# A change to a kernel

A Trainium2 kernel in Tile for eight cores. Each change is traced through the code before it is run; then its result is given, and at the end why.

## The inputs

From the reference program:

~~~python
kernel_name = 'mk_adaln_d1_jaxref_r8_4a8789'
_drawn_inputs = setup_float32
def setup_float32(seed: int=0):
    np.random.seed(seed)
    _w = jnp.asarray
    def _L0_attn_setup():
        import jax, jax.numpy as jnp
        import numpy as np
        N_HEAD = 16
        key = jax.random.key(0)
        k1, k2, k3 = jax.random.split(key, 3)
        B, T, C = (4, 256, 256)
        x = jax.random.normal(k1, (B, T, C), dtype=jnp.float32)
        w_attn = jax.random.normal(k2, (C, 3 * C), dtype=jnp.float32) * (1.0 / np.sqrt(C))
        b_attn = jnp.zeros((3 * C,), dtype=jnp.float32)
        w_proj = jax.random.normal(k3, (C, C), dtype=jnp.float32) * (1.0 / np.sqrt(C))
        b_proj = jnp.zeros((C,), dtype=jnp.float32)
        return {'x': x, 'w_attn': w_attn, 'b_attn': b_attn, 'w_proj': w_proj, 'b_proj': b_proj}
    _L0_attn_in = _L0_attn_setup()
    def _L0_ffn_setup():
        import jax, jax.numpy as jnp
        import numpy as np
        GROUP_SIZE = 64
        def ternary_quant(w_fp32, g=GROUP_SIZE):
            w = w_fp32.astype(jnp.bfloat16)
            w_g = w.reshape(-1, g)
            scale = jnp.clip(jnp.mean(jnp.abs(w_g), axis=-1, keepdims=True), 1e-08, None)
            q = jnp.clip(jnp.round(w_g / scale), -1, 1)
            w_hat = (q * scale).reshape(w.shape)
            return w + jax.lax.stop_gradient(w_hat - w)
        def rms_norm(x):
            eps = jnp.finfo(x.dtype).eps.astype(jnp.float32)
            xf = x.astype(jnp.float32)
            inv = jax.lax.rsqrt(jnp.mean(xf * xf, axis=-1, keepdims=True) + eps)
            return (xf * inv).astype(x.dtype)
        key = jax.random.key(0)
        k1, k2, k3 = jax.random.split(key, 3)
        B, S, D = (2, 256, 256)
        H = 4 * D
        x = jax.random.normal(k1, (B, S, D), dtype=jnp.float32).astype(jnp.bfloat16)
        w_gate_up = jax.random.normal(k2, (2 * H, D), dtype=jnp.float32) * 0.02
        w_proj = jax.random.normal(k3, (D, H), dtype=jnp.float32) * 0.02
        return {'x': x, 'w_gate_up': w_gate_up, 'w_proj': w_proj}
    _L0_ffn_in = _L0_ffn_setup()
    _L0_c = _w((lambda *s: np.random.randn(*s).astype(np.float32) * 0.05)(4, 256))
    _L0_wmod = _w((lambda *s: np.random.randn(*s).astype(np.float32) * 0.05)(256, 6 * 256) * 256 ** (-0.5))
    _d = {'L0_attn_x': _L0_attn_in['x'], 'L0_attn_w_attn': _L0_attn_in['w_attn'], 'L0_attn_b_attn': _L0_attn_in['b_attn'], 'L0_attn_w_proj': _L0_attn_in['w_proj'], 'L0_attn_b_proj': _L0_attn_in['b_proj'], 'L0_ffn_w_gate_up': _L0_ffn_in['w_gate_up'], 'L0_ffn_w_proj': _L0_ffn_in['w_proj'], 'L0_c': _L0_c, 'L0_wmod': _L0_wmod}
    _x0 = _d['L0_attn_x']
    _d['L0_attn_x'] = jax.random.normal(jax.random.fold_in(jax.random.key(0), 1), (4, 256, 256), dtype=_x0.dtype)
    del _x0
    return _d
def setup_float32(seed=0):
    import zlib
    import numpy as np
    out = dict(_drawn_inputs(seed))
    spreads = {'L0_attn_b_attn': (0.0, 0.293), 'L0_attn_b_proj': (0.0, 0.303)}
    factors = {}
    for name, (base, spread) in spreads.items():
        noise = np.random.default_rng([zlib.crc32(name.encode()), seed]).standard_normal(out[name].shape)
        drawn = base * np.exp(spread * noise) if base else spread * noise
        out[name] = jnp.asarray(drawn.astype(out[name].dtype))
    for name, factor in factors.items():
        out[name] = (out[name] * factor).astype(out[name].dtype)
    return out
def setup_inputs():
    return {k: jnp.asarray(v).astype(jnp.bfloat16) for k, v in setup_float32(0).items()}
~~~

## The kernel

This version passes the check below.

~~~python
from contextlib import ExitStack
import numpy as np
import concourse.bass as bass
from concourse import mybir
BF = mybir.dt.bfloat16
F32 = mybir.dt.float32
ACT = mybir.ActivationFunctionType
ALU = mybir.AluOpType
AX = mybir.AxisListType
ET = mybir.EngineType
NEG = -1.0e30
MAGIC = 12582912.0
def input_shard_spec():
    b = ("core_a", "core_b")
    r = ("core_a", "core_b", "hbm")
    return {
        "L0_attn_x": (b, None, None),
        "L0_c": (b, None),
        "L0_ffn_w_gate_up": (r, None),
        "L0_ffn_w_proj": (None, r),
    }
def _consts():
    import ml_dtypes
    c = np.zeros((2, 128, 384), np.float32)
    k = np.arange(128)
    for h in range(2):
        tok = 2 * np.arange(64) + h
        m = np.where(k[None, :] <= tok[:, None], 0.0, NEG)
        c[h, :, 128:256] = np.concatenate([m, m])
        c[h, :, 256:384] = np.concatenate([m, m])
    return c.astype(ml_dtypes.bfloat16)
def kernel(tc, ins, outs):
    nc = tc.nc
    V, S, G, T, SP = nc.vector, nc.scalar, nc.gpsimd, nc.tensor, nc.sync
    cdram = nc.inline_tensor(_consts(), name="kconst")
    groups = [list(range(8))]
    with (
        tc.sbuf_pool(name="sb", bufs=1) as sb,
        tc.psum_pool(name="ps", bufs=1) as ps,
        ExitStack() as stack,
        tc.manual_schedule(engines={ET.PE, ET.Activation, ET.DVE, ET.Pool, ET.SP}),
    ):
        def bank(name, tag, shape=(128, 512), dt=F32):
            return ps.tile(list(shape), dt, name=name, tag=tag, bufs={"s1": 4, "s2": 3, "y": 1}[tag])
        LNEXP = "natural_log_exp_and_others"
        S.preload_act_table_set(LNEXP)
        xt = sb.tile([128, 2, 256], BF, name="xt")
        SP.dma_start(out=xt[:], in_=ins["L0_attn_x"][0].rearrange("(t p) n -> p t n", p=128))
        ct = sb.tile([128, 2], BF, name="ct")
        wmod = sb.tile([128, 2, 1536], BF, name="wmod")
        wm = ins["L0_wmod"].rearrange("(p k) n -> p k n", k=2)
        S.dma_start(out=ct[:], in_=ins["L0_c"][0, :].rearrange("(p k) -> p k", k=2))
        S.dma_start(out=wmod[:, :, 0:512], in_=wm[:, :, 0:512])
        wa = sb.tile([128, 2, 768], BF, name="wa")
        wf = sb.tile([128, 768], BF, name="wf")
        SP.dma_start(
            out=wf[:, 0:512].rearrange("p (k n) -> p k n", k=2),
            in_=ins["L0_ffn_w_gate_up"].rearrange("(k p) n -> p k n", p=128),
        )
        SP.dma_start(out=wa[:], in_=ins["L0_attn_w_attn"].rearrange("(k p) n -> p k n", p=128))
        ph = T.snap(T.partition_id() % 2)
        h = SP.snap(SP.partition_id() % 2)
        ones = sb.tile([128, 128], BF, name="ones")
        V.memset(ones[:], 1.0)
        bz = sb.tile([128, 128], BF, name="bz")
        V.memset(bz[:], 0.0)
        S.dma_start(out=bz[0:6, :], in_=ins["L0_attn_b_attn"].rearrange("(a n) -> a n", a=6))
        S.dma_start(out=bz[6:8, :], in_=ins["L0_attn_b_proj"].rearrange("(a n) -> a n", a=2))
        SP.dma_start(
            out=wf[:, 512:768].rearrange("p (k n) -> p k n", k=2),
            in_=ins["L0_ffn_w_proj"].rearrange("(k p) n -> p k n", p=128),
        )
        cd = cdram[bass.ds(h, 1), :, :].rearrange("a p f -> p (a f)")
        kTx = [sb.tile([128, 2, 3, 128], BF, name="kTx%d" % p) for p in range(2)]
        for p in range(2):
            o = slice(64 - 64 * p, 128 - 64 * p)
            SP.dma_start(out=kTx[p][o].rearrange("p j t k -> p j (t k)"), in_=cd[o, :].unsqueeze(1).to_broadcast([64, 2, 384]))
        SP.dma_start(out=wmod[:, :, 512:1536], in_=wm[:, :, 512:1536])
        xo = sb.tile([128, 256], BF, name="xo")
        SP.dma_start(out=xo[:], in_=ins["L0_attn_x"][0].rearrange("(q h) n -> h q n", h=2)[bass.ds(h, 1)].rearrange("a q n -> q (a n)"))
        wp = sb.tile([128, 2, 256], BF, name="wp")
        SP.dma_start(out=wp[:], in_=ins["L0_attn_w_proj"].rearrange("(k p) n -> p k n", p=128))
        vaug = sb.tile([128, 2, 16, 17], BF, name="vaug")
        V.memset(vaug[:], 1.0)
        eps1 = sb.tile([128, 1], F32, name="eps1")
        V.memset(eps1[:], 1e-5)
        eps2 = sb.tile([128, 1], F32, name="eps2")
        V.memset(eps2[:], float(np.finfo(np.float32).eps))
        ident = sb.tile([128, 128], BF, name="ident")
        G.memset(ident[:], 1.0)
        G.affine_select(out=ident[:], in_=ident[:], pattern=[[1, 128]], base=0, channel_multiplier=-1,
                        compare_op=ALU.is_equal, fill=0.0)
        hmx = [sb.tile([128, 4, 64], BF, name="hmx%d" % p) for p in range(2)]
        cc_ = sb.tile([128, 2], F32, name="cc_")
        sg_ = sb.tile([128, 3, 2], F32, name="sg_")
        for p in range(2):
            if p:
                G.tensor_scalar(out=cc_[:], in0=ct[:], scalar1=-80.0, scalar2=None, op0=ALU.max)
            a, o = slice(64 * p, 64 * p + 64), slice(64 - 64 * p, 128 - 64 * p)
            G.memset(hmx[p][:], 1.0)
            G.affine_select(out=hmx[p][a], in_=hmx[p][a], pattern=[[-16, 4], [0, 64]], base=0, channel_multiplier=1,
                            compare_op=ALU.is_ge, fill=0.0)
            G.affine_select(out=hmx[p][a], in_=hmx[p][a], pattern=[[16, 4], [0, 64]], base=15, channel_multiplier=-1,
                            compare_op=ALU.is_ge, fill=0.0)
            G.affine_select(out=hmx[p][o], in_=hmx[p][o], pattern=[[0, 4], [1, 64]], base=0, channel_multiplier=-1,
                            compare_op=ALU.is_equal, fill=0.0)
        qTx = [sb.tile([128, 2, 2, 64], BF, name="qTx%d" % p) for p in range(2)]
        for p in range(2):
            V.memset(qTx[p][:], 1.0)
        pT = sb.tile([128, 4, 4, 2, 2, 64], BF, name="pT")
        G.memset(pT[:, :, :, 1, 0, :], 0.0)
        wmine = sb.tile([128, 768], BF, name="wmine")
        wall = sb.tile([128, 8, 512], BF, name="wall")
        wlp = sb.tile([128, 8, 256], BF, name="wlp")
        mcol = sb.tile([128, 1], BF, name="mcol")
        V.memset(mcol[:], 1.0 / 1024)
        cc = stack.enter_context(tc.collective(replica_groups=groups, shared_outs=[wall[:], wlp[:]], sems=2))
        warm = bank("warm", "y")
        def fill(n, w=128, bk=None):
            for _ in range(n):
                T.matmul((bk or warm)[:, 0:w], lhsT=ones[:], rhs=ones[:].unsqueeze(1).to_broadcast([128, w // 128, 128]), start=True, stop=True)
        fill(6, 512)
        w3 = wf[:].rearrange("p (g n) -> p g n", n=64)
        asum = sb.tile([128, 12], F32, name="asum")
        scl = sb.tile([128, 12], BF, name="scl")
        rcp = sb.tile([128, 12], F32, name="rcp")
        u_ = sb.tile([128, 12, 64], BF, name="u_")
        qt = sb.tile([128, 12, 64], BF, name="qt")
        wq = sb.tile([128, 768], BF, name="wq")
        def quant_a(g0_, g1_):
            V.tensor_reduce(out=asum[:, g0_:g1_], in_=w3[:, g0_:g1_], axis=AX.X, op=ALU.add, apply_absolute_value=True)
        def quant_s(a, b):
            G.tensor_scalar(out=scl[:, a:b], in0=asum[:, a:b], scalar1=1.0 / 64, scalar2=1e-8, op0=ALU.mult, op1=ALU.max)
            G.tensor_scalar(out=rcp[:, a:b], in0=scl[:, a:b], scalar1=1.0 + 2.0 ** -20, scalar2=None, op0=ALU.mult)
        def quant_u(a, b):
            G.tensor_tensor(out=u_[:, a:b], in0=w3[:, a:b], in1=rcp[:, a:b].unsqueeze(2).to_broadcast([128, b - a, 64]), op=ALU.mult)
        def quant_b1(a, b):
            V.tensor_scalar(out=u_[:, a:b], in0=u_[:, a:b], scalar1=1.0, scalar2=-1.0, op0=ALU.min, op1=ALU.max)
        def quant_b2(a, b):
            V.tensor_scalar(out=qt[:, a:b], in0=u_[:, a:b], scalar1=MAGIC, scalar2=-MAGIC, op0=ALU.add, op1=ALU.add)
        def quant_c(a, b):
            G.tensor_tensor(out=wq[:, a * 64:b * 64].rearrange("p (g n) -> p g n", n=64), in0=qt[:, a:b],
                            in1=scl[:, a:b].unsqueeze(2).to_broadcast([128, b - a, 64]), op=ALU.mult)
        hn = sb.tile([128, 2, 256], BF, name="hn")
        st = sb.tile([128, 2, 6], F32, name="st")
        mv = sb.tile([128, 2, 2], F32, name="mv")
        lv = sb.tile([128, 2], F32, name="lv")
        rs = sb.tile([128, 2], F32, name="rs")
        sc = sb.tile([128, 2], BF, name="sc")
        V.bn_stats(out=st[:, 0, :], in_=xt[:, 0, :])
        V.bn_stats(out=st[:, 1, :], in_=xt[:, 1, :])
        for t in range(2):
            V.bn_aggr(out=mv[:, t, :], in_=st[:, t, :])
        S.activation(out=sg_[:, 0], in_=cc_[:], func=ACT.Exp, scale=-1.0)
        S.activation(out=sg_[:, 1], in_=sg_[:, 0], func=ACT.Ln, bias=1.0)
        S.activation(out=sg_[:, 2], in_=sg_[:, 1], func=ACT.Exp, scale=-1.0)
        S.activation(out=lv[:], in_=mv[:, :, 1], func=ACT.Ln, bias=eps1[:])
        S.activation(out=rs[:], in_=lv[:], func=ACT.Exp, scale=-0.5)
        V.tensor_tensor(out=sc[:], in0=sg_[:, 2], in1=ct[:], op=ALU.mult)
        quant_a(0, 4)
        for t in range(2):
            V.tensor_scalar(out=hn[:, t, :], in0=xt[:, t, :], scalar1=mv[:, t, 0:1], scalar2=rs[:, t:t + 1],
                            op0=ALU.subtract, op1=ALU.mult)
        quant_a(4, 8)
        def modcols(mps, which, col):
            for cb in range(2):
                for k in range(2):
                    o = which * 256 + cb * 128
                    T.matmul(mps[:, col + cb:col + cb + 1], lhsT=wmod[:, k, o:o + 128], rhs=sc[:, k:k + 1],
                             start=(k == 0), stop=(k == 1))
        mc = sb.tile([128, 12], F32, name="mc")
        mps = bank("mps", "s2", (128, 4))
        hT = sb.tile([128, 2, 256], BF, name="hT")
        tps = [bank("tp%d" % cb, "s2", (128, 256)) for cb in range(2)]
        bps = bank("bps", "s1", (128, 8))
        def tpmm(t):
            for cb in range(2):
                T.matmul(tps[cb][:, t * 128:(t + 1) * 128], lhsT=hn[:, t, cb * 128:(cb + 1) * 128], rhs=ident[:],
                         start=(t == 0), stop=(t == 1))
        modcols(mps, 0, 0)
        modcols(mps, 1, 2)
        S.copy(out=mc[:, 0:2], in_=mps[:, 0:2])
        S.activation(out=mc[:, 2:4], in_=mps[:, 2:4], func=ACT.Identity, bias=1.0)
        tpmm(0)
        tpmm(1)
        T.matmul(bps[:], lhsT=bz[:], rhs=ident[:, 0:8], start=True, stop=True)
        V.tensor_scalar(out=hT[:, 0, :], in0=tps[0][:], scalar1=mc[:, 2:3], scalar2=mc[:, 0:1], op0=ALU.mult, op1=ALU.add)
        S.activation(out=hT[:, 1, :], in_=tps[1][:], func=ACT.Identity, scale=mc[:, 3:4], bias=mc[:, 1:2])
        V.tensor_copy(out=mc[:, 4:12], in_=bps[:])
        quant_a(8, 12)
        quant_s(0, 12)
        bvc = sb.tile([128, 2], BF, name="bvc")
        G.tensor_copy(out=bvc[:], in_=mc[:, 8:10])
        qe = [sb.tile([128, 2, 2, 4, 64], BF, name="qe%d" % p) for p in range(2)]
        def qmm(out, J):
            for cb in range(2):
                T.matmul(out, lhsT=wa[:, cb, J * 128:(J + 1) * 128], rhs=hT[:, cb, bass.ds(ph, 128, 2)], start=(cb == 0), stop=(cb == 1))
        def kmm(out, J):
            for cb in range(2):
                T.matmul(out, lhsT=wa[:, cb, 256 + J * 128:256 + (J + 1) * 128], rhs=hT[:, cb, :], start=(cb == 0), stop=(cb == 1))
        def evac_q(u, src, e):
            J, p = u // 2, u % 2
            r = slice(64 * p, 64 * p + 64)
            out, in_, b = qTx[p][r, J].rearrange("p c q -> p (c q)"), src[r], mc[r, 4 + J:5 + J]
            if e is S:
                S.activation(out=out, in_=in_, func=ACT.Identity, bias=b)
            else:
                e.tensor_scalar(out=out, in0=in_, scalar1=b, scalar2=None, op0=ALU.add)
        def evac_k(u, src):
            J, p = u // 2, u % 2
            r = slice(64 * p, 64 * p + 64)
            S.activation(out=kTx[p][r, J, 0:2].rearrange("p t k -> p (t k)"), in_=src[r], func=ACT.Identity, bias=mc[r, 6 + J:7 + J])
            G.tensor_copy(out=kTx[p][r, J, 2], in_=kTx[p][r, J, 0])
        def expand(u, c0, c1, e):
            J, p, n = u // 2, u % 2, c1 - c0
            e.tensor_tensor(out=qe[p][:, J, c0:c1], in0=qTx[p][:, J, c0:c1].unsqueeze(2).to_broadcast([128, n, 4, 64]),
                            in1=hmx[p][:].unsqueeze(1).to_broadcast([128, n, 4, 64]), op=ALU.mult)
        qp0 = bank("qp0", "s1", (128, 128))
        kp0 = bank("kp0", "s1", (128, 256))
        qmm(qp0[:], 0)
        kmm(kp0[:], 0)
        qk1 = bank("qk1", "y", (128, 384))
        qmm(qk1[:, 0:128], 1)
        kmm(qk1[:, 128:384], 1)
        evac_q(0, qp0[:], V)
        evac_k(0, kp0[:])
        evac_q(1, qp0[:], S)
        expand(0, 1, 2, V)
        expand(0, 0, 1, V)
        V.reciprocal(out=rcp[:], in_=rcp[:])
        quant_u(0, 8)
        evac_k(1, kp0[:])
        expand(1, 0, 2, V)
        evac_q(2, qk1[:, 0:128], S)
        evac_k(2, qk1[:, 128:384])
        quant_u(8, 12)
        vp = bank("vp", "s2", (128, 2, 256))
        def vmm(t):
            for cb in range(2):
                T.matmul(vp[:, t, :], lhsT=hT[:, cb, t * 128:(t + 1) * 128], rhs=wa[:, cb, 512:768], start=(cb == 0), stop=(cb == 1))
        vmm(0)
        vmm(1)
        nm = sb.tile([128, 4, 2, 2], BF, name="nm")
        def pass1(u, between=None):
            J, par = u // 2, u % 2
            hi = bank("hi%d" % u, "s1", (128, 2, 256))
            for p in range(2):
                T.matmul(hi[:, p, :], lhsT=qe[par][:, J, 1, 2 * p:2 * p + 2, :].rearrange("p a b -> p (a b)"),
                         rhs=kTx[par][:, J, 0:2, :].rearrange("p t k -> p (t k)"), start=(p == 0), stop=(p == 1))
            if between:
                between()
            lo = bank("lo%d" % u, "s1", (128, 2, 128))
            for p in range(2):
                T.matmul(lo[:, p, :], lhsT=qe[par][:, J, 0, 2 * p:2 * p + 2, :].rearrange("p a b -> p (a b)"),
                         rhs=kTx[par][:, J, 2, :], start=(p == 0), stop=(p == 1))
            def reduce(c):
                with nc.allow_low_precision(reason="row max rounded to bf16, used alike in numerator and denominator"):
                    V.tensor_reduce(out=nm[:, u, c, :], in_=(hi if c else lo)[:], axis=AX.X, op=ALU.max, negate=True)
            return reduce
        def pass2(u, between=None):
            J, par = u // 2, u % 2
            b1 = bank("b1%d" % u, "s2", (128, 4, 64))
            T.matmul(b1[:], lhsT=kTx[par][:, J, 1, :], rhs=qe[par][:, J, 1], start=True, stop=False)
            if between:
                between()
            b0 = bank("b0%d" % u, "s2", (128, 2, 4, 64))
            T.matmul(b0[:, 1], lhsT=kTx[par][:, J, 0, :], rhs=qe[par][:, J, 1], start=True, stop=False)
            T.matmul(b0[:, 0], lhsT=kTx[par][:, J, 2, :], rhs=qe[par][:, J, 0], start=False, stop=False)
            def shift(out, c, p, stop):
                T.matmul(out[:, 2 * p:2 * p + 2, :], lhsT=nm[:, u, c, p:p + 1].to_broadcast([128, 128]), rhs=ident[:],
                         start=False, stop=stop)
            def finish():
                for p in range(2):
                    shift(b1, 1, p, p == 1)
                S.activation(out=pT[:, u, :, 1, 1, :], in_=b1[:], func=ACT.Exp, scale=0.25)
                for p in range(2):
                    shift(b0[:, 1], 1, p, False)
                for p in range(2):
                    shift(b0[:, 0], 0, p, p == 1)
                S.activation(out=pT[:, u, :, 0].rearrange("k i c q -> k c i q"), in_=b0[:], func=ACT.Exp, scale=0.25)
            return finish
        def pv(u, yp):
            for i in range(4):
                hd = 4 * u + i
                for t in range(2):
                    T.matmul(yp[:, hd % 8, :], lhsT=pT[:, u, i, t].rearrange("k c q -> k (c q)"), rhs=vaug[:, t, hd, :],
                             start=(t == 0), stop=(t == 1))
        def quant_t0():
            wtp = bank("wtp0", "s1", (128, 512), BF)
            for rb in range(2):
                for db in range(2):
                    T.transpose(wtp[:, db * 256 + rb * 128:db * 256 + (rb + 1) * 128],
                                wq[:, rb * 256 + db * 128:rb * 256 + (db + 1) * 128], ident[:])
            state["wtp0"] = wtp
        def quant_t1():
            wtp = bank("wtp1", "s1", (128, 256), BF)
            for cb in range(2):
                T.transpose(wtp[:, cb * 128:(cb + 1) * 128], wq[:, 512 + cb * 128:512 + (cb + 1) * 128], ident[:])
            S.copy(out=wmine[:, 512:768], in_=wtp[:])
        def gather_w(i):
            dst, src, sem = ((wall, wmine[:, 0:512], cc.sems[0]), (wlp, wmine[:, 512:768], cc.sems[1]))[i]
            inc = cc.remote_dma_broadcast_einops(dst[:], src, remote_sem=sem, repeat="R p f -> S p R f")
            cc.wait_inc(sem, inc, acquire=[dst[:]])
            if i:
                stack.close()
        mc2 = sb.tile([128, 10], F32, name="mc2")
        ccb = sb.tile([128, 2], BF, name="ccb")
        gm = sb.tile([128, 4], F32, name="gm")
        gs = sb.tile([128, 4], F32, name="gs")
        gc = sb.tile([128, 4], BF, name="gc")
        bpg = sb.tile([128, 2], BF, name="bpg")
        grow = sb.tile([128, 512], BF, name="grow")
        wpg = sb.tile([128, 2, 256], BF, name="wpg")
        state = {}
        def gates_alloc():
            state["mps2"] = bank("mps2", "s2", (128, 10))
        def gates_a():
            mps2 = state["mps2"]
            modcols(mps2, 3, 0)
            modcols(mps2, 4, 2)
            modcols(mps2, 2, 4)
            modcols(mps2, 5, 6)
            for cb in range(2):
                for k in range(2):
                    T.matmul(mps2[:, 8 + cb:9 + cb], lhsT=wp[:, k, cb * 128:(cb + 1) * 128], rhs=bvc[:, k:k + 1],
                             start=(k == 0), stop=(k == 1))
        def gates_m():
            mps2 = state["mps2"]
            S.copy(out=mc2[:], in_=mps2[:])
            S.activation(out=ccb[:], in_=mps2[:, 2:4], func=ACT.Identity, bias=1.0)
        def gates_b():
            g = mc2[:, 4:8]
            G.tensor_scalar(out=gs[:], in0=g, scalar1=0.0, scalar2=0.5, op0=ALU.is_ge, op1=ALU.subtract)
            G.tensor_tensor(out=gm[:], in0=g, in1=gs[:], op=ALU.mult)
            G.tensor_scalar(out=gm[:], in0=gm[:], scalar1=0.125, scalar2=4.0, op0=ALU.max, op1=ALU.mult)
            G.tensor_tensor(out=gc[:], in0=gm[:], in1=gs[:], op=ALU.mult)
        def gates_c(g):
            if g == 0:
                state["gps"] = bank("gps", "s1")
            gps = state["gps"]
            for i in (2 * g, 2 * g + 1):
                T.matmul(gps[:, i * 128:(i + 1) * 128], lhsT=gc[:, i:i + 1].to_broadcast([128, 128]), rhs=ident[:],
                         start=True, stop=True)
        def gates_d(g):
            o, i = grow[:, g * 256:g * 256 + 256], state["gps"][:, g * 256:g * 256 + 256]
            if g == 0:
                V.tensor_copy(out=o, in_=i)
            else:
                S.copy(out=o, in_=i)
            if g == 0:
                for cb in range(2):
                    G.tensor_tensor(out=wpg[:, cb, :], in0=wp[:, cb, :], in1=grow[:, 0:256], op=ALU.mult)
        red = pass1(0)
        red(1)
        red(0)
        evac_q(3, qk1[:, 0:128], S)
        evac_k(3, qk1[:, 128:384])
        S.copy(out=vaug[:, :, :, 0:16], in_=vp[:].rearrange("p t (h d) -> p t h d", d=16))
        red = pass1(1, lambda: pass2(0)())
        expand(2, 0, 2, V)
        red(1)
        quant_b1(0, 8)
        red(0)
        quant_b2(0, 8)
        quant_c(0, 8)
        expand(3, 0, 2, V)
        red = pass1(2)
        gates_alloc()
        gates_a()
        quant_b1(8, 12)
        quant_b2(8, 12)
        red(1)
        red(0)
        gates_m()
        gates_b()
        quant_c(8, 12)
        G.tensor_tensor(out=mc[:, 10:12], in0=mc[:, 10:12], in1=mc2[:, 8:10], op=ALU.add)
        G.tensor_tensor(out=bpg[:], in0=mc[:, 10:12], in1=gc[:, 0:2], op=ALU.mult)
        pass2(1)()
        dsb = sb.tile([128, 2, 128], BF, name="dsb")
        def dsb_mm(cb):
            G.tensor_scalar(out=dsb[:, cb, :], in0=ident[:], scalar1=mc2[:, cb:cb + 1], scalar2=None, op0=ALU.mult)
        ypa = bank("ypa", "y", (128, 8, 17))
        red = pass1(3)
        red(1)
        pv(0, ypa)
        red(0)
        pass2(2)()
        yn = sb.tile([128, 256], BF, name="yn")
        yT = sb.tile([128, 2, 128], BF, name="yT")
        rc = sb.tile([128, 2, 8], F32, name="rc")
        def recip(half, yp):
            V.reciprocal(out=rc[:, half, :], in_=yp[:, :, 16])
        def norm(half, yp):
            V.tensor_tensor(out=yn[:, half * 128:(half + 1) * 128].rearrange("p (h d) -> p h d", d=16), in0=yp[:, :, 0:16],
                            in1=rc[:, half, :].unsqueeze(2).to_broadcast([128, 8, 16]), op=ALU.mult)
        fin = pass2(3, quant_t0)
        V.tensor_copy(out=wmine[:, 0:512], in_=state["wtp0"][:])
        gather_w(0)
        dsb_mm(0)
        fin()
        gates_c(0)
        gates_d(0)
        pv(1, ypa)
        recip(0, ypa)
        norm(0, ypa)
        quant_t1()
        gather_w(1)
        dsb_mm(1)
        ytp = [None, None]
        def ytrans(half):
            ytp[half] = bank("ytp%d" % half, "s2", (128, 128), BF)
            T.transpose(ytp[half][:], yn[:, half * 128:(half + 1) * 128], ident[:])
        def ycopy(half):
            V.tensor_copy(out=yT[:, half], in_=ytp[half][:])
        ypb = bank("ypb", "s1", (128, 8, 17))
        pv(2, ypb)
        pv(3, ypb)
        ytrans(0)
        recip(1, ypb)
        norm(1, ypb)
        S.copy(out=yT[:, 0], in_=ytp[0][:])
        zp = bank("zp", "s1", (128, 256))
        T.matmul(zp[:], lhsT=ident[:], rhs=xo[:], start=True, stop=False)
        for cb in range(2):
            T.matmul(zp[:, cb * 128:(cb + 1) * 128], lhsT=bpg[:, cb:cb + 1].to_broadcast([128, 128]), rhs=ident[:], start=False, stop=False)
        ytrans(1)
        ycopy(1)
        T.matmul(zp[:], lhsT=yT[:, 0, :], rhs=wpg[:, 0, :], start=False, stop=False)
        junk = bank("junk", "y")
        T.matmul(zp[:], lhsT=yT[:, 1, :], rhs=wpg[:, 1, :], start=False, stop=True)
        gates_c(1)
        gates_d(1)
        cbp = bank("cbp", "s2", (128, 256))
        for cb in range(2):
            T.matmul(cbp[:, cb * 128:(cb + 1) * 128], lhsT=ccb[:, cb:cb + 1].to_broadcast([128, 128]), rhs=ident[:], start=True, stop=True)
        cbrow = sb.tile([128, 256], BF, name="cbrow")
        S.copy(out=cbrow[:], in_=cbp[:])
        x1 = zp
        st2 = sb.tile([128, 6], F32, name="st2")
        mv2 = sb.tile([128, 2], F32, name="mv2")
        lv2 = sb.tile([128, 1], F32, name="lv2")
        rs2 = sb.tile([128, 1], F32, name="rs2")
        V.bn_stats(out=st2[:], in_=x1[:])
        V.bn_aggr(out=mv2[:], in_=st2[:])
        S.activation(out=lv2[:], in_=mv2[:, 1:2], func=ACT.Ln, bias=eps1[:])
        S.activation(out=rs2[:], in_=lv2[:], func=ACT.Exp, scale=-0.5)
        S.preload_act_table(ACT.Silu)
        h2 = sb.tile([128, 256], BF, name="h2")
        dg = sb.tile([128, 128], BF, name="dg")
        h2T = sb.tile([128, 2, 128], BF, name="h2T")
        tp2 = [bank("tp2%d" % cb, "s2", (128, 128)) for cb in range(2)]
        for cb in range(2):
            T.matmul(tp2[cb][:], lhsT=dsb[:, cb, :], rhs=ones[:], start=True, stop=False)
        fill(16, bk=junk)
        V.scalar_tensor_tensor(out=h2[:], in0=x1[:], scalar=mv2[:, 0:1], in1=cbrow[:], op0=ALU.subtract, op1=ALU.mult)
        x1s = sb.tile([128, 256], F32, name="x1s")
        S.copy(out=x1s[:], in_=x1[:])
        V.tensor_scalar(out=dg[:], in0=ident[:], scalar1=rs2[:], scalar2=None, op0=ALU.mult)
        for cb in range(2):
            T.matmul(tp2[cb][:], lhsT=h2[:, cb * 128:(cb + 1) * 128], rhs=dg[:], start=False, stop=True)
        for cb in range(2):
            V.tensor_copy(out=h2T[:, cb, :], in_=tp2[cb][:])
        fill(4, bk=junk)
        wg = wall[:]
        def wcol(db, hid):
            r, o = hid // 256, hid % 256
            return wg[:, r, db * 256 + o:db * 256 + o + 128]
        fT = sb.tile([128, 8, 128], BF, name="fT")
        sg = sb.tile([128, 8, 128], BF, name="sg")
        sq = sb.tile([128, 8, 128], BF, name="sq")
        def square(j0, j1, e):
            e.tensor_tensor(out=sq[:, j0:j1, :], in0=fT[:, j0:j1, :], in1=fT[:, j0:j1, :], op=ALU.mult)
        gps_ = [bank("gp%d" % i, "s2", (128, 2, 128)) for i in range(3)]
        gps_.append(None)
        ups_ = [None] * 4
        def gmm(ci, ten, base):
            for db in range(2):
                for j in range(2):
                    T.matmul(ten[:, j, :], lhsT=wcol(db, base + (2 * ci + j) * 128), rhs=h2T[:, db, :],
                             start=(db == 0 and j == 0), stop=(db == 1 and j == 1))
        def gate_act(ci):
            S.activation(out=sg[:, 2 * ci:2 * ci + 2, :], in_=gps_[ci][:], func=ACT.Silu)
        def upp_mul(ci):
            V.tensor_tensor(out=fT[:, 2 * ci:2 * ci + 2, :], in0=ups_[ci][:], in1=sg[:, 2 * ci:2 * ci + 2, :], op=ALU.mult)
        def gate(ci):
            if gps_[ci] is None:
                gps_[ci] = bank("gp%d" % ci, "s2", (128, 2, 128))
            gmm(ci, gps_[ci], 0)
            gate_act(ci)
        def upp(ci):
            ups_[ci] = bank("up%d" % ci, "s1", (128, 2, 128))
            gmm(ci, ups_[ci], 1024)
            upp_mul(ci)
        ups_[0] = bank("up0", "s1", (128, 2, 128))
        for db in range(2):
            for ten, base in ((gps_[0], 0), (ups_[0], 1024)):
                for j in range(2):
                    T.matmul(ten[:, j, :], lhsT=wcol(db, base + j * 128), rhs=h2T[:, db, :],
                             start=(db == 0 and j == 0), stop=(db == 1 and j == 1))
        gate_act(0)
        upp_mul(0)
        square(0, 2, V)
        gate(1)
        upp(1)
        square(2, 4, G)
        gate(2)
        gate(3)
        S.preload_act_table_set(LNEXP)
        upp(2)
        square(4, 5, G)
        upp(3)
        ssp = bank("ssp", "s2", (128, 1))
        fp = bank("fp", "s1", (128, 256))
        def ssm(js):
            for j in js:
                T.matmul(ssp[:], lhsT=sq[:, j, :], rhs=mcol[:], start=(j == 0), stop=(j == 7))
        def fpm(js):
            for j in js:
                T.matmul(fp[:], lhsT=fT[:, j, :], rhs=wlp[:, j, :], start=(j == 0), stop=(j == 7))
        square(5, 8, V)
        fpm(range(0, 8))
        ssm(range(0, 8))
        li = sb.tile([128, 1], F32, name="li")
        ri = sb.tile([128, 1], F32, name="ri")
        S.activation(out=li[:], in_=ssp[:], func=ACT.Ln, bias=eps2[:])
        S.activation(out=ri[:], in_=li[:], func=ACT.Exp, scale=-0.5)
        fpg = sb.tile([128, 256], F32, name="fpg")
        ot = sb.tile([128, 256], BF, name="ot")
        V.tensor_tensor(out=fpg[:], in0=fp[:], in1=grow[:, 256:512], op=ALU.mult)
        V.scalar_tensor_tensor(out=ot[:], in0=fpg[:], scalar=ri[:], in1=x1s[:], op0=ALU.mult, op1=ALU.add)
        oall = sb.tile([128, 8, 256], BF, name="oall")
        ov = outs[0].rearrange("b (p h) c -> p b (h c)", h=2)
        edges = (0, 16, 48, 80, 112, 128)
        pieces = [slice(a, b) for a, b in zip(edges, edges[1:])]
        with tc.collective(replica_groups=groups, shared_outs=[oall[:]], sems=5) as cc:
            for pc, sem in zip(pieces, cc.sems):
                inc = cc.remote_dma_broadcast_einops(oall[pc], ot[pc], remote_sem=sem, repeat="R p f -> S p R f")
                cc.wait_inc(sem, inc, acquire=[oall[pc]])
        for pc, e in zip(pieces, (SP, S, SP, S, SP)):
            e.dma_start(out=ov[pc], in_=oall[pc].rearrange("p (b h) c -> p b (h c)", h=2))
~~~

## The check

Each version is built for the chip and then run in the instruction-level simulator with its race detector on. The run must end, and the outputs must be finite and agree with the reference within bounds. A version can fail by a data race, a semaphore race, a deadlock, NaN or inf, wrong values, a read of memory that it has not written, or a refusal by the build. The simulator fills memory that was never written with NaN and refuses most reads of bytes that still belong to an earlier tile. Tile gives a tile its slot at its first write; tiles of one tag take their slots in the order in which the code first writes them, while other ready work may be reordered; a deadlock over slots is found when the kernel is built. The race detector takes semaphore waits and drains, with what follows from them, as order. Queue order serves between TensorE's matmuls and transposes, except in the row-tile case below; on another engine it does not order a compute instruction's write after an earlier compute instruction's read, whatever the distance. It also counts as data races, when nothing orders them, two engines on one PSUM bank and 32-partition quadrant, reads included; two matmuls from different row tiles of one tiling mode into one bank and quadrant; and two Pool instructions in which different Q7 cores both read or both write the same 16 partitions, the cores being counted from each operand's start partition. A wait on an engine's compute instruction covers its earlier compute instructions. Most reads of SBUF or PSUM bytes last written under another tensor's name are refused, padding included.

## Change 1, to the kernel above

~~~diff
--- before.py
+++ after.py
@@ -219,7 +219,7 @@
         kp0 = bank("kp0", "s1", (128, 256))
         qmm(qp0[:], 0)
         kmm(kp0[:], 0)
-        qk1 = bank("qk1", "y", (128, 384))
+        qk1 = bank("qk1", "s2", (128, 384))
         qmm(qk1[:, 0:128], 1)
         kmm(qk1[:, 128:384], 1)
         evac_q(0, qp0[:], V)
@@ -234,7 +234,7 @@
         evac_q(2, qk1[:, 0:128], S)
         evac_k(2, qk1[:, 128:384])
         quant_u(8, 12)
-        vp = bank("vp", "s2", (128, 2, 256))
+        vp = bank("vp", "y", (128, 2, 256))
         def vmm(t):
             for cb in range(2):
                 T.matmul(vp[:, t, :], lhsT=hT[:, cb, t * 128:(t + 1) * 128], rhs=wa[:, cb, 512:768], start=(cb == 0), stop=(cb == 1))
@@ -313,20 +313,16 @@
         wpg = sb.tile([128, 2, 256], BF, name="wpg")
         state = {}
         def gates_alloc():
-            state["mps2"] = bank("mps2", "s2", (128, 10))
+            state["mps2"] = bank("mps2", "s2", (128, 8))
         def gates_a():
             mps2 = state["mps2"]
             modcols(mps2, 3, 0)
             modcols(mps2, 4, 2)
             modcols(mps2, 2, 4)
             modcols(mps2, 5, 6)
-            for cb in range(2):
-                for k in range(2):
-                    T.matmul(mps2[:, 8 + cb:9 + cb], lhsT=wp[:, k, cb * 128:(cb + 1) * 128], rhs=bvc[:, k:k + 1],
-                             start=(k == 0), stop=(k == 1))
         def gates_m():
             mps2 = state["mps2"]
-            S.copy(out=mc2[:], in_=mps2[:])
+            S.copy(out=mc2[:, 0:8], in_=mps2[:])
             S.activation(out=ccb[:], in_=mps2[:, 2:4], func=ACT.Identity, bias=1.0)
         def gates_b():
             g = mc2[:, 4:8]
@@ -355,8 +351,8 @@
         red(0)
         evac_q(3, qk1[:, 0:128], S)
         evac_k(3, qk1[:, 128:384])
+        red = pass1(1, lambda: pass2(0)())
         S.copy(out=vaug[:, :, :, 0:16], in_=vp[:].rearrange("p t (h d) -> p t h d", d=16))
-        red = pass1(1, lambda: pass2(0)())
         expand(2, 0, 2, V)
         red(1)
         quant_b1(0, 8)
@@ -367,23 +363,26 @@
         red = pass1(2)
         gates_alloc()
         gates_a()
-        quant_b1(8, 12)
-        quant_b2(8, 12)
         red(1)
         red(0)
         gates_m()
         gates_b()
-        quant_c(8, 12)
-        G.tensor_tensor(out=mc[:, 10:12], in0=mc[:, 10:12], in1=mc2[:, 8:10], op=ALU.add)
-        G.tensor_tensor(out=bpg[:], in0=mc[:, 10:12], in1=gc[:, 0:2], op=ALU.mult)
         pass2(1)()
         dsb = sb.tile([128, 2, 128], BF, name="dsb")
         def dsb_mm(cb):
             G.tensor_scalar(out=dsb[:, cb, :], in0=ident[:], scalar1=mc2[:, cb:cb + 1], scalar2=None, op0=ALU.mult)
-        ypa = bank("ypa", "y", (128, 8, 17))
+        ypab = bank("ypa", "y", (128, 138))
+        ypa = ypab[:, 0:136].rearrange("p (h d) -> p h d", d=17)
         red = pass1(3)
         red(1)
         pv(0, ypa)
+        for cb in range(2):
+            for k in range(2):
+                T.matmul(ypab[:, 136 + cb:137 + cb], lhsT=wp[:, k, cb * 128:(cb + 1) * 128], rhs=bvc[:, k:k + 1],
+                         start=(k == 0), stop=(k == 1))
+        S.copy(out=mc2[:, 8:10], in_=ypab[:, 136:138])
+        G.tensor_tensor(out=mc[:, 10:12], in0=mc[:, 10:12], in1=mc2[:, 8:10], op=ALU.add)
+        G.tensor_tensor(out=bpg[:], in0=mc[:, 10:12], in1=gc[:, 0:2], op=ALU.mult)
         red(0)
         pass2(2)()
         yn = sb.tile([128, 256], BF, name="yn")
@@ -396,16 +395,19 @@
                             in1=rc[:, half, :].unsqueeze(2).to_broadcast([128, 8, 16]), op=ALU.mult)
         fin = pass2(3, quant_t0)
         V.tensor_copy(out=wmine[:, 0:512], in_=state["wtp0"][:])
+        quant_b1(8, 12)
         gather_w(0)
-        dsb_mm(0)
         fin()
         gates_c(0)
+        quant_b2(8, 12)
+        quant_c(8, 12)
         gates_d(0)
         pv(1, ypa)
         recip(0, ypa)
         norm(0, ypa)
         quant_t1()
         gather_w(1)
+        dsb_mm(0)
         dsb_mm(1)
         ytp = [None, None]
         def ytrans(half):
~~~

### Trace

**Step 1. Hunks in order.**
- `qk1`: tag "y" to "s2", shape (128, 384).
- `vp`: tag "s2" to "y", shape (128, 2, 256).
- `gates_alloc`/`gates_a`/`gates_m`: `mps2` narrows from 10 to 8 columns, the four `wp`×`bvc` matmuls leave, and the copy goes to `mc2[:, 0:8]`.
- The `vaug` copy out of `vp` moves behind `pass1(1, lambda: pass2(0)())`.
- `quant_b1/b2(8, 12)` leave the place after `gates_a`, and `quant_c(8, 12)` leaves the place after `gates_b`. The two Pool ops for `mc[:, 10:12]` and `bpg` leave the place after `gates_b`.
- `ypa` becomes a view of `ypab` (128, 138). The `wp`×`bvc` matmuls write columns 136 and 137 after `pv(0, ypa)`, then come an S copy to `mc2[:, 8:10]` and the two Pool ops.
- `quant_b1(8, 12)` goes before `gather_w(0)`, `quant_b2`/`quant_c` after `gates_c(0)`, and `dsb_mm(0)` after `gather_w(1)`.

**Step 2. Tag s2, three slots.** The first writes now run mps, tp0, tp1, qk1, b10, b00, mps2, b11, b01, b12, b02, b13, b03, ytp0, and so on.
- Does qk1, as fourth tile, find a slot? mps is last read by `S.copy(out=mc[:, 0:2]...` and the Identity activation into `mc[:, 2:4]`. Both depend only on `modcols`, earlier on PE. They also precede every S instruction that needs qk1. The slot comes free.
- b10 and b00 take the slots of tp0 and tp1, whose readers are the two `hT` evacuations. `qmm` itself needs `hT`, so these are done.
- mps2, seventh, needs qk1 or an exp-drained bank. The last qk1 reader is `evac_k(3, qk1[:, 128:384])` on S, written before `pass1(1...)`. It waits for nothing that PE issues after `gates_a`.
- b11 follows b10, which the first exp of `pass2(0)` frees. b01 follows b00, freed by the second exp. b12 follows mps2, whose readers in `gates_m` precede the `pass2(1)` exps on S.

From there the rotation holds no tile that waits on a later one.

**Step 3. Tag y, one slot.** The order is warm, vp, ypa, junk.
- warm has only the writes of `fill(6, 512)`, all on PE before `vmm(0)`.
- vp is released by the moved `vaug` copy. Could PE block at ypa's first write while S waits for PE? `pv(0, ypa)` is the first write, after `pass1(3)`. On S, the copy stands behind `evac_k(3)` and the two exps of `pass2(0)`. Those need the `b10` and `b00` matmuls, which PE issued inside `pass1(1)`, before `pass1(2)` and `pass1(3)`. The graph has no backward edge.
- junk is first written at `fill(16, bk=junk)`, after ypa's last reader `norm(0, ypa)`.

The total stays 4 + 3 + 1 = 8 banks. qk1 takes 1536 bytes and ypab 552, so each fits a 2 KiB bank.

**Step 4. vaug before its readers.** `S.copy(out=vaug[:, :, :, 0:16]...` is still written before `pv(0, ypa)`, the first reader. Column 16 holds 1.0 from `V.memset(vaug[:], 1.0)`. The dependence is traced and gets its wait.

**Step 5. The ypa bank's accumulation.** `ypab[:, 0:136]` viewed with d=17 gives 8 heads. Head 7 covers columns 119 to 135, so 136 and 137 are disjoint from it.
- Does a `start=True` in this bank destroy an open group? In the PSUM page of the Trainium skill, a first matmul clears the written-bits of the whole bank over its quadrants and leaves the data. In `pv(0)`, i=0 runs t=0 start and t=1 stop, i=1 likewise, and i=3 ends before the new matmuls.
- cb=0 runs k=0 start, k=1 stop into 136. cb=1 then clears bits, but column 136 needs no more adding. `pv(1, ypa)` starts heads 4 to 7 later; heads 0 to 3 and columns 136 and 137 keep their data.

No group is open when another begins.

**Step 6. Bank conflict on ypa.** `S.copy(out=mc2[:, 8:10], in_=ypab[:, 136:138])` reads the bank that PE writes next in `pv(1, ypa)`, at other columns. The skill calls such an overlap a collision even at disjoint columns. What orders them? Both accesses are to one tensor, and Tile serialises any same-bank pair of two engines within a tensor, so `pv(1)` waits for the copy. V's `recip(0, ypa)` follows `pv(1)`, hence also the S read. The read/read pair of S and V is therefore ordered through PE.

The vp copy is the only reader of its bank. qk1's readers after `kmm(qk1[:, 128:384], 1)` are all on S, so no second engine joins them.

**Step 7. mc2 and the bias chain.** `S.copy(out=mc2[:, 0:8], in_=mps2[:])` has 8 columns on each side. All of mps2's 8 columns are written: 0-1, 2-3, 4-5, 6-7 by four `modcols`.
- `gates_b` reads 4:8 and `dsb_mm` 0:2, written there.
- Columns 8:10 have one reader, the Pool add, placed after the new S copy.
- `bpg` needs `gc`, produced by `gates_b` earlier on Pool, and feeds `zp` far later.
- `wp` and `bvc` are written by the SP load and an early Pool copy.

Pool touches only SBUF in these lines. All operands start at partition 0 and span 128, so each Q7 core meets only its own partitions.

**Step 8. The moved quantisation.** Does anything read `wq[:, 512:768]` before `quant_c(8, 12)`? `quant_t0` reads up to column 511 (rb=1, db=1 ends at 512). `quant_t1` alone reads 512 on, and it stands after `quant_c`. `u_[:, 8:12]` comes from `quant_u(8, 12)`, and the V order b1, b2 is kept. The same-engine chain through `u_` gets its wait from Tile, since the skill warns that the drain does not give it.

**Step 9. In-order queues and the gathers.**
- Pool now waits at the `mc` add for S, which waits for `pv(0)`. `pv(0)` needs exps of unit 0, `vaug`, and PE past `pass1(3)`. `hi3`/`lo3` need s1 slots freed by V reductions, and those wait on no later Pool work.
- PE's `quant_t1` waits for `quant_c`, which waits for V's `quant_b2`, behind `quant_b1` and the `wmine` copy. The last needs `quant_t0`, earlier on PE.
- `gather_w(0)` sends `wmine[:, 0:512]` only. Even if its wait held Pool, every core can send that half without `quant_c(8, 12)`.
- `dsb_mm(0)` now sits beside `dsb_mm(1)`, and the first reader of `dsb` is the `tp2` matmul, later. The internals of `cc` are not printed; nothing moved adds an increment.

**Step 10. Weighing.** No fault was found: arithmetic is unchanged, slots drain in order, and no unwritten byte is read. The riskiest new access is the S read of `ypab[:, 136:138]` between two PE bursts into one bank. It is closed by the single tile `ypab = bank("ypa", "y", (128, 138))`, whose same-bank accesses are serialised. The forecast is that the version passes.

Verdict before the run: it passes the check (chance of passing: 89 in 100).

### Result

The version passed the check.

## Why change 1 passed

A near version read memory that it had not written, or went out of bounds:

~~~text
concourse.bass_interp.WorkerFailure: Worker process crashed during simulation: 1 (exit code 1), 2 (exit code 1), 3 (exit code 1), 4 (exit code 1), 5 (exit code 1), 6 (exit code 1), 7 (exit code 1), 8 (exit code 1)
Worker 1 raised RuntimeError: Attempt to read data for sbuf tensor mc2_265 (id: 50) accessed memory that's uninitialized
(The other workers' errors are in this exception's `raised`, and on stderr.)
~~~

From that version to this one:

~~~diff
--- before.py
+++ after.py
@@ -368,6 +368,4 @@
         gates_m()
         gates_b()
-        G.tensor_tensor(out=mc[:, 10:12], in0=mc[:, 10:12], in1=mc2[:, 8:10], op=ALU.add)
-        G.tensor_tensor(out=bpg[:], in0=mc[:, 10:12], in1=gc[:, 0:2], op=ALU.mult)
         pass2(1)()
         dsb = sb.tile([128, 2, 128], BF, name="dsb")
@@ -384,4 +382,6 @@
                          start=(k == 0), stop=(k == 1))
         S.copy(out=mc2[:, 8:10], in_=ypab[:, 136:138])
+        G.tensor_tensor(out=mc[:, 10:12], in0=mc[:, 10:12], in1=mc2[:, 8:10], op=ALU.add)
+        G.tensor_tensor(out=bpg[:], in0=mc[:, 10:12], in1=gc[:, 0:2], op=ALU.mult)
         red(0)
         pass2(2)()
~~~

The easiest place to break was the split of `mc2`. In the kernel before the change, `S.copy(out=mc2[:], in_=mps2[:])` wrote all ten columns before Pool added `mc2[:, 8:10]`. Now `S.copy(out=mc2[:, 0:8], in_=mps2[:])` writes eight, and columns 8:10 exist only after `S.copy(out=mc2[:, 8:10], in_=ypab[:, 136:138])`, behind `pv(0, ypa)`. The near version left the Pool add of `mc2[:, 8:10]` and the `bpg` multiply right after `gates_b()`. In the code's order no write of those two columns came first, so there was nothing to wait for. Its message names `mc2_265` as uninitialized SBUF data. This version places the add below the second copy, so Tile traces a read after that write.

The rule is in the stated check and the message: bytes must be written before they are read. The order is in the code.

The other risk is sharing the `ypa` bank. The PSUM page of the Trainium skill says that a first matmul clears the written-bits of the bank, not its data. Each group there stops before the next starts, and columns 136 and 137 lie outside the 136 of the eight heads. `mps2` now has eight columns, and four `modcols` calls write all of them.

The trace in hindsight. The forecast was right. Step 7 decided it: it found that columns 8:10 have "one reader, the Pool add, placed after the new S copy", which is what the near version lacked. Step 9 left the internals of `cc` open with "Even if its wait held Pool"; by the settled facts, `cc.wait_inc` executes nothing and holds no engine by default. The pass settles, at the build, that the slots of steps 2 and 3 do not deadlock and, in the simulator, the bank sharing of steps 5 and 6. A chip run is not run.

To carry over. When a change splits one whole-tile copy into two and delays the second part, check every reader of the delayed columns and confirm that it stands below the new write in the code.
